# A change to a kernel

A Trainium2 kernel in raw Bass. Each change is traced through the code before it is run; then its result is given, and at the end why.

## The kernel

This version passes the check below. Parts that the changes do not touch are left out, as marked.

~~~python
import concourse.bass as bass
from concourse import mybir
from contextlib import ExitStack
f32 = mybir.dt.float32
f32r = mybir.dt.float32r
i32 = mybir.dt.int32
u32 = mybir.dt.uint32
u8 = mybir.dt.uint8
ALU = mybir.AluOpType
ACT = mybir.ActivationFunctionType
AX = mybir.AxisListType.X
P = 128
SEQ, LEN = 32, 32
TOK = SEQ * LEN
TILES = TOK // P
HALVES = 2
HT = TILES // HALVES
HW = HT * P
BPT = P // LEN
C_EXP, C_PAIRS = 8, 4
C_BLK = C_PAIRS + 1
F_EXP, F_PAIRS = 16, 8
F_BLK = F_PAIRS + 1
F_GROUPS, F_TOPK, F_SCALE = 4, 4, 2.5
HEADS, DH = 16, 64
HB = HEADS // 2
KEYS = LEN + 1
M_EXP, M_FF = 8, 512
M_BLK = M_FF // P
POSN = 2 * LEN - 1
ATT_SCALE = 8.0
MASKED = -1e30
LN_EPS = 1e-5
NORM_EPS = 1e-12
TINY = 2e-38
PAD = 96
C0, F0, Q0 = 0, 2 * C_BLK * P, 2 * C_BLK * P + 2 * F_BLK * P
WCOLS = Q0 + HEADS * DH
V_LNG, V_LNB, V_B1, V_B2, V_GN = 0, 8, 16, 48, 56
V_ROWS = 57
def two_layers(nc, a, out):
    comb_c_dram = nc.dram_tensor("comb_c", [C_EXP, TOK], f32, kind="Internal").ap()
    comb_f_dram = nc.dram_tensor("comb_f", [F_EXP, TOK], f32, kind="Internal").ap()
    gate_m_dram = nc.dram_tensor("gate_m", [M_EXP, TOK], f32, kind="Internal").ap()
    bias_dram = nc.dram_tensor("rel_bias", [HEADS, LEN, LEN], f32, kind="Internal").ap()
    ctx = ExitStack()
    with ctx:
        def sb(name, shape, dt=f32):
            return ctx.enter_context(nc.sbuf_tensor(name, shape, dt))
        def sem(name):
            return ctx.enter_context(nc.semaphore(name))
# ... lines 52 to 65 left out
        base_bias = sb("base_bias", [P, HEADS, LEN])
        v_diag = sb("v_diag", [P, TILES, BPT, DH])
        k_diag = sb("k_diag", [P, SEQ, 2, KEYS])
        ident = sb("ident", [P, P])
        vec_rows = sb("vec_rows", [V_ROWS, P])
        vec = sb("vec", [P, V_ROWS])
        small_rows = sb("small_rows", [SEQ + C_EXP, DH])
        wt_rows = sb("wt_rows", [C_EXP, P])
        wt_T = sb("wt_T", [P, PAD])
        wg_T = sb("wg_T", [P, PAD])
        gk = sb("gk", [P, PAD])
        router_w = sb("router_w", [P, PAD])
        router_b = sb("router_b", [P, M_EXP])
        f_bias = sb("f_bias", [P, F_EXP])
        rp_w1 = sb("rp_w1", [P, P])
        rp_w2 = sb("rp_w2", [P, HEADS])
        rp_b2 = sb("rp_b2", [HEADS, 1])
        rp_T = sb("rp_T", [P, 2, POSN])
        rp_out = sb("rp_out", [HEADS, POSN])
        pos_i = sb("pos_i", [POSN, 1], i32)
        pos = sb("pos", [POSN, 1])
        g_out = sb("g_out", [P, P])
        qk_scale = sb("qk_scale", [P, 2, DH])
        s_dup = sb("s_dup", [P, DH])
        null_b = sb("null_b", [P, HEADS])
        nv_col = sb("nv_col", [P, 1])
        nv_sel = sb("nv_sel", [P, HB, HEADS])
        nv_out = sb("nv_out", [P, P])
        pn_T = sb("pn_T", [P, P])
        mask_u8 = sb("mask_u8", [P, TILES, LEN], u8)
        mask_add = sb("mask_add", [P, TILES, LEN])
        ahead8 = sb("ahead8", [P, 8, 8])
        ahead4 = sb("ahead4", [P, 4, 4])
        iota_i = sb("iota_i", [P, F_EXP], i32)
        iota16 = sb("iota16", [P, F_EXP])
        eps = sb("eps", [P, 1])
        r_z = sb("r_z", [P, TILES, 16])
# ... lines 103 to 120 left out
        rstd = sb("rstd", [P, TILES])
        rp_mv = sb("rp_mv", [POSN, 2, 2])
        rp_st = sb("rp_st", [POSN, 6])
        rp_sd = sb("rp_sd", [POSN, 2])
        n2 = sb("n2", [P, TILES + 1, HEADS])
        rn = sb("rn", [P, TILES + 1, HEADS])
# ... lines 127 to 135 left out
        with nc.sbuf_tensor("arena1", [P, 9216], f32) as arena1:
# ... lines 137 to 143 left out
        early = att_bias[:, :, :, :].rearrange("p t h k -> p (t h k)")
        rp_rows = early[0:POSN, 0:5 * P].rearrange("p (n c) -> p n c", c=P)
        rp_h = early[0:POSN, 5 * P:7 * P].rearrange("p (n c) -> p n c", c=P)
        c_hid = arena1[:, 0:C_BLK * TOK].rearrange("p (b t) -> p b t", t=TOK)
        c_gate = arena1[:, C_BLK * TOK:(C_BLK + C_PAIRS) * TOK].rearrange("p (b t) -> p b t", t=TOK)
# ... lines 149 to 156 left out
        xc_T = arena2[:, 6464:6720].rearrange("p (r c) -> p r c", c=P)
        w2_hi = (w_hi[:, M_EXP * M_FF:WCOLS], w2b_hi[:, :])
        w2_lo = (w_lo[:, M_EXP * M_FF:WCOLS], w2b_lo[:, :])
        f_gate = arena2[:, :].rearrange("p (b t) -> p b t", t=TOK)
        m_gate = arena2[:, :].rearrange("p (b t) -> p b t", t=TOK)
# ... lines 162 to 173 left out
        ps = ctx.enter_context(nc.psum_tensor("ps", [P, 8, 512], f32))
        def bank(n):
            return ps[:, n, :]
        def split_cols(base, blocks, b):
            return lambda w: w[:, base:base + 2 * blocks * P].rearrange(
                "p (g c) -> p g c", g=2)[:, :, b * P:(b + 1) * P]
# ... lines 180 to 182 left out
        CH_F, CH_Q, CH_N = C_BLK, C_BLK + F_BLK, C_BLK + F_BLK + 2
        ld = {n: sem("ld_" + n) for n in (
            "x", "small", "vec", "wc", "wf", "wq", "cd", "fd", "wo", "kv", "gk", "rp", "att", "null",
            "comb_c", "gate_c0", "gate_c1", "comb_f", "gate_f0", "gate_f1", "bias_w", "bias_r", "w1", "w2",
            "gate_mw", "out")}
        m_gate_in = [sem(f"ld_gate_m{e}") for e in range(M_EXP)]
        ready = sem("pool_ready")
        pool_lo = sem("pool_lo")
        pool_mul = sem("pool_mul")
# ... lines 192 to 197 left out
        pool_chain = sem("pool_chain")
# ... lines 199 to 255 left out
        v_var = sem("v_var")
        v_xn = sem("v_xn")
        v_k = sem("v_k")
        v_kv = sem("v_kv")
        v_kd = sem("v_kd")
        v_nv = sem("v_nv")
        v_n2 = sem("v_n2")
        v_red = sem("v_red")
        v_qhat = sem("v_qhat")
        v_bias = sem("v_bias")
        v_max = sem("v_max")
        v_rs = sem("v_rs")
        v_pT = sem("v_pT")
        v_pn = sem("v_pn")
        v_wo = sem("v_wo")
        v_y = sem("v_y")
        v_out = sem("v_out")
        v_chain = sem("v_chain")
        block = ctx.enter_context(nc.Block())
        @block.sync
        def _(sp):
            for s in range(HALVES):
                sp.dma_start(x_tok[:, s * HT:(s + 1) * HT, :],
                             a["x"].rearrange("b s c -> (b s) c").rearrange("(t p) c -> p t c", p=P)
                             [:, s * HT:(s + 1) * HT, :]).then_inc(ld["x"], 16)
            sp.dma_start(wt_rows[:, :], a["L0_cond_wt"]).then_inc(ld["small"], 16)
            sp.dma_start(small_rows[0:SEQ, :], a["cond_64"]).then_inc(ld["small"], 16)
            sp.dma_start(small_rows[SEQ:SEQ + C_EXP, :], a["L0_cond_wg"]).then_inc(ld["small"], 16)
            cview = w_stage[:, C0:C0 + 2 * C_BLK * P].rearrange("p (g c) -> p g c", g=2)
            fview = w_stage[:, F0:F0 + 2 * F_BLK * P].rearrange("p (g c) -> p g c", g=2)
            for view, pre, n, s in ((cview, "L0_cond_", C_PAIRS, "wc"), (fview, "L0_ffn_", F_PAIRS, "wf")):
                for g, name in enumerate(("gate", "up")):
                    sp.dma_start(view[:, g, 0:n * P].rearrange("p (e m) -> p e m", m=DH),
                                 a[pre + "w_" + name].rearrange("e h m -> h e m")).then_inc(ld[s], 16)
                    sp.dma_start(view[:, g, n * P:(n + 1) * P], a[pre + "sw_" + name]).then_inc(ld[s], 16)
            sp.dma_start(c_down[:, 0:C_PAIRS, :], a["L0_cond_w_down"].rearrange("(q e) m c -> (e m) q c", e=2))\
                .then_inc(ld["cd"], 16)
            sp.dma_start(c_down[:, C_PAIRS, :], a["L0_cond_sw_down"]).then_inc(ld["cd"], 16)
            sp.dma_start(w_stage[:, Q0:WCOLS], a["L1_cond_Wq"]).then_inc(ld["wq"], 16)
            sp.dma_start(f_down[:, 0:F_PAIRS, :], a["L0_ffn_w_down"].rearrange("(q e) m c -> (e m) q c", e=2))\
                .then_inc(ld["fd"], 16)
            sp.dma_start(f_down[:, F_PAIRS, :], a["L0_ffn_sw_down"]).then_inc(ld["fd"], 16)
            sp.dma_start(w_kv[:, :], a["L1_cond_Wkv"]).then_inc(ld["kv"], 16)
            sp.dma_start(w_out[:, :, :], a["L1_cond_Wout"].rearrange("(b p) c -> p b c", p=P))\
                .then_inc(ld["wo"], 16)
            sp.wait_ge(v_combT, 1)
            sp.dma_start(comb_c_dram.rearrange("e (t k) -> (e t) k", k=P), comb_T[0:C_EXP * TILES, :])\
                .then_inc(ld["comb_c"], 16)
            sp.wait_ge(ld["comb_c"], 16)
            for s in range(HALVES):
                for e in range(2):
                    sp.dma_start(c_gate[e * DH:(e + 1) * DH, :, s * HW:(s + 1) * HW],
                                 comb_c_dram.rearrange("(q e) k -> e q k", e=2)[e, :, s * HW:(s + 1) * HW]
                                 .partition_broadcast(DH)).then_inc(ld[f"gate_c{s}"], 16)
            sp.wait_ge(v_combT, 2)
            sp.dma_start(comb_f_dram.rearrange("e (t k) -> (e t) k", k=P), comb_T[:, :])\
                .then_inc(ld["comb_f"], 16)
            sp.wait_ge(ld["comb_f"], 16)
            for s in range(HALVES):
                for e in range(2):
                    sp.dma_start(f_gate[e * DH:(e + 1) * DH, :, s * HW:(s + 1) * HW],
                                 comb_f_dram.rearrange("(q e) k -> e q k", e=2)[e, :, s * HW:(s + 1) * HW]
                                 .partition_broadcast(DH)).then_inc(ld[f"gate_f{s}"], 16)
            sp.wait_ge(v_rp, 8)
            row = rp_out[:, 0:LEN]
            skew = bass.AP(row.tensor, row.offset + LEN - 1, [list(row.ap[0]), [-1, LEN], [1, LEN]])
            sp.dma_start(bias_dram, skew).then_inc(ld["bias_w"], 16)
            sp.wait_ge(ld["bias_w"], 16)
            for s in range(BPT):
                sp.dma_start(base_bias[s * LEN:(s + 1) * LEN, :, :], bias_dram.rearrange("h i j -> i h j")).then_inc(ld["bias_r"], 16)
            sp.wait_ge(pool_lo, CH_N)
            sp.wait_ge(act_chunk, CH_N)
            w1_stage = w_stage[:, 0:M_EXP * M_FF].rearrange("p (e f) -> p e f", f=M_FF)
            sp.dma_start(w1_stage, a["L1_ffn_W1"].rearrange("e h f -> h e f")).then_inc(ld["w1"], 16)
            sp.wait_ge(pe_down, 4)
            sp.dma_start(k_tok[:, TILES, :], a["cond_64"][0, :].partition_broadcast(P)).then_inc(ld["null"], 16)
            sp.wait_ge(pool_w1, M_EXP)
            sp.wait_ge(act_w1, M_EXP)
            w2_stage = w_stage[:, 0:M_EXP * M_FF].rearrange("p (e b c) -> p e b c", e=M_EXP, c=P)
            for e in range(M_EXP):
                sp.dma_start(w2_stage[:, e], a["L1_ffn_W2"][e].rearrange("(b p) c -> p b c", p=P))\
                    .then_inc(ld["w2"], 16)
            sp.wait_ge(v_combT, 3)
            sp.dma_start(gate_m_dram.rearrange("e (t k) -> (e t) k", k=P), comb_T[0:M_EXP * TILES, :])\
                .then_inc(ld["gate_mw"], 16)
            sp.wait_ge(ld["gate_mw"], 16)
            for e in range(M_EXP):
                sp.dma_start(m_gate[:, e, :], gate_m_dram[e].partition_broadcast(P)).then_inc(m_gate_in[e], 16)
            for s in range(HALVES):
                sp.wait_ge(v_out, s + 1)
                sp.dma_start(out.rearrange("b s c -> (b s) c").rearrange("(t p) c -> p t c", p=P)
                             [:, s * HT:(s + 1) * HT, :], x_tok[:, s * HT:(s + 1) * HT, :])\
                    .then_inc(ld["out"], 16)
            sp.wait_ge(ld["out"], 32)
        @block.gpsimd
        def _(pool):
            n_chain = [0]
            def link(ins):
                n_chain[0] += 1
                ins.then_inc(pool_chain, 1)
                pool.wait_ge(pool_chain, n_chain[0])
            link(pool.memset(ident[:, :], 0.0))
            pool.affine_select(out=ident[:, :], in_=ident[:, :], compare_op=ALU.not_equal, fill=1.0, base=0,
                               pattern=[[-1, P]], channel_multiplier=1).then_inc(ready, 1)
            pool.memset(g_tok_T, 0.0).then_inc(ready, 1)
            link(pool.memset(gk[:, :], 0.0))
            link(pool.memset(router_w[:, :], 0.0))
            pool.memset(half_neg[:, :], -0.5)
            link(pool.memset(eps_t[:, :], LN_EPS))
            for t, n in ((ahead8, 8), (ahead4, 4)):
                link(pool.memset(t[:, :, :], 0.0))
                pool.affine_select(out=t[:, :, :], in_=t[:, :, :], compare_op=ALU.is_gt, fill=TINY, base=0,
                                   pattern=[[1, n], [-1, n]], channel_multiplier=0).then_inc(ready, 1)
            for t, name, rows in ((0, "L1_ffn_ln_g", 8), (8, "L1_ffn_ln_b", 8), (48, "L1_ffn_b2", 8)):
                pool.dma_start(vec_rows[t:t + rows, :], a[name]).then_inc(ld["vec"], 16)
            pool.dma_start(vec_rows[V_B1:V_B2, :], a["L1_ffn_b1"].rearrange("e (b p) -> (e b) p", p=P))\
                .then_inc(ld["vec"], 16)
            pool.dma_start(vec_rows[V_GN:V_ROWS, :], a["L1_cond_g_norm"].unsqueeze(0)).then_inc(ld["vec"], 16)
            pool.iota(pos_i[:, :], pattern=[[0, 1]], base=LEN - 1, channel_multiplier=-1).then_inc(ready, 1)
            pool.iota(iota_i[:, :], pattern=[[1, F_EXP]], base=0, channel_multiplier=0).then_inc(ready, 1)
            for n, name in enumerate(("w0", "b0", "g0", "b1", "g1")):
                src = a["L1_cond_" + name]
                src = src[0, :] if name == "w0" else src
                pool.dma_start(rp_rows[:, n, :], src.partition_broadcast(POSN)).then_inc(ld["rp"], 16)
            pool.dma_start(rp_w1[:, :], a["L1_cond_w1"]).then_inc(ld["rp"], 16)
            pool.dma_start(rp_w2[:, :], a["L1_cond_w2"]).then_inc(ld["rp"], 16)
            pool.dma_start(rp_b2[:, :], a["L1_cond_b2"].unsqueeze(1)).then_inc(ld["rp"], 16)
            pool.dma_start(gk[:, 0:F_EXP], a["L0_ffn_gate_kernel"]).then_inc(ld["gk"], 16)
            pool.dma_start(f_bias[:, :], a["L0_ffn_gate_bias"].partition_broadcast(P)).then_inc(ld["gk"], 16)
            pool.dma_start(router_w[:, 0:M_EXP], a["L1_ffn_router_W"]).then_inc(ld["gk"], 16)
            pool.dma_start(router_b[:, :], a["L1_ffn_router_b"].partition_broadcast(P)).then_inc(ld["gk"], 16)
            for n, name in enumerate(("q_scale", "k_scale")):
                pool.dma_start(qk_scale[:, n, :], a["L1_cond_" + name].partition_broadcast(P))\
                    .then_inc(ld["att"], 16)
            pool.dma_start(null_b[:, :], a["L1_cond_null_attn_bias"].partition_broadcast(P)).then_inc(ld["att"], 16)
            pool.dma_start(g_out[:, :], a["L1_cond_g_out"].partition_broadcast(P)).then_inc(ld["att"], 16)
            for s in range(BPT):
                pool.dma_start(mask_u8[s * LEN:(s + 1) * LEN, :, :],
                               a["mask_BxS_bf1"].rearrange("(t s) j -> s t j", s=BPT)[s].partition_broadcast(LEN))\
                    .then_inc(ld["att"], 16)
            for h in range(2):
                pool.dma_start(nv_col[h * DH:(h + 1) * DH, :], a["cond_64"][1, :].unsqueeze(1))\
                    .then_inc(ld["att"], 16)
            def split(n):
                pool.wait_ge(act_chunk, n + 1)
                c = chunks[n]
                pool.tensor_tensor(c(w_lo), c(w_stage), c(w_hi).bitcast(f32), ALU.subtract).then_inc(pool_lo, 1)
            for n in range(CH_N):
                split(n)
                if n == C_BLK:
                    pool.memset(k_diag[:, :, :, :], 0.0).then_inc(ready, 1)
                    pool.memset(v_diag[:, :, :, :], 0.0).then_inc(ready, 1)
                    pool.memset(nv_sel[:, :, :], 0.0).then_inc(ready, 1)
                    pool.memset(nv_out[:, :], 0.0).then_inc(ready, 1)
                    pool.memset(pn_T[:, :], 0.0).then_inc(ready, 1)
            for s in range(HALVES):
                pool.wait_ge(ld[f"gate_c{s}"], 32)
                cols = slice(s * HW, (s + 1) * HW)
                for q in (3,):
                    pool.wait_ge(v_hid, C_BLK * s + q + 1)
                    pool.tensor_tensor(c_hid[:, q, cols], c_hid[:, q, cols], c_gate[:, q, cols], ALU.mult)\
                        .then_inc(pool_mul, 1)
            for s in range(HALVES):
                cols = slice(s * HW, (s + 1) * HW)
                pool.wait_ge(ld[f"gate_f{s}"], 32)
                for q in (5, 6, 7):
                    pool.wait_ge(v_hid, 2 * C_BLK + F_BLK * s + q + 1)
                    pool.tensor_tensor(f_hid[:, q, cols], f_hid[:, q, cols], f_gate[:, q, cols], ALU.mult)\
                        .then_inc(pool_mul, 1)
            pool.wait_ge(ld["bias_r"], 16 * BPT)
            for s in range(BPT):
                b = base_bias[s * LEN:(s + 1) * LEN, :, :]
                pool.affine_select(out=b, in_=b, compare_op=ALU.is_ge, fill=MASKED, base=0,
                                   pattern=[[0, HEADS], [-1, LEN]], channel_multiplier=1).then_inc(pool_bias, 1)
                pool.wait_ge(pool_bias, s + 1)
            def rstd_of(n, cols):
                m = cols.stop - cols.start
                link(pool.tensor_tensor(var_e[:, cols], mv[:, cols, 1], eps_t[:, 0:m], ALU.add))
                pool.tensor_tensor(rstd[:, cols], var_e[:, cols], half_neg[:, 0:m], ALU.pow).then_inc(pool_rstd, 1)
            for s in range(HALVES):
                pool.wait_ge(v_var, s + 1)
                rstd_of(s, slice(s * HT, (s + 1) * HT))
            def subtract(t):
                pool.wait_ge(v_max, t + 1)
                pool.tensor_tensor(s_buf[:, t % 2], s_buf[:, t % 2],
                                   smax[:, t % 2, :].unsqueeze(2).broadcast_to([P, HEADS, KEYS]), ALU.subtract)\
                    .then_inc(pool_sub, 1)
            def probs(t):
                pool.wait_ge(v_rs, t + 1)
                if t >= 2:
                    pool.wait_ge(v_pT, t - 1)
                pool.tensor_tensor(p_buf[:, t % 2], e_buf[:, t % 2, :, 0:LEN],
                                   ssum[:, t % 2, :].unsqueeze(2).broadcast_to([P, HEADS, LEN]), ALU.mult)\
                    .then_inc(pool_prob, 1)
            def split_w1(e):
                pool.wait_ge(act_w1, e + 1)
                c = slice(e * M_FF, (e + 1) * M_FF)
                pool.tensor_tensor(w_lo[:, c], w_stage[:, c], w_hi[:, c].bitcast(f32), ALU.subtract)\
                    .then_inc(pool_w1, 1)
            def norms(t):
                pool.wait_ge(v_st, t + 1)
                rstd_of(0, slice(t, t + 1))
                pool.wait_ge(v_st2, t + 1)
                rstd_of(0, slice(t, t + 1))
# ... lines 460 to 470 left out
            def low_input(k):
                pool.wait_ge(act_xe, 2 * (k + 1))
                if k >= 2:
                    pool.wait_ge(pe_m_up, M_BLK * (k - 1))
                pool.tensor_tensor(act_lo[:, (k % 2) * HW:(k % 2 + 1) * HW], x_exp[:, k % 2],
                                   act_hi[:, (k % 2) * HW:(k % 2 + 1) * HW].bitcast(f32), ALU.subtract)\
                    .then_inc(pool_xe, 1)
            def split_w2(e):
                pool.wait_ge(act_w2, e + 1)
                pool.tensor_tensor(w2_lo[e % 2], w_stage[:, e * M_FF:(e + 1) * M_FF], w2_hi[e % 2].bitcast(f32),
                                   ALU.subtract).then_inc(pool_w2, 1)
            low_input(0)
            norms(TILES - 1)
            steps = M_EXP * HALVES
            for k in range(1, steps + 3):
                if k < steps:
                    low_input(k)
                if k % 2 and k // 2 < M_EXP:
                    split_w2(k // 2)
                if k >= 3:
                    j = k - 3
                    pool.wait_ge(v_y, j + 1)
                    if j >= 2:
                        pool.wait_ge(pool_acc, j)
                        pool.tensor_tensor(y_acc[:, j % 2], y_acc[:, j % 2], y_tmp[:, j % 2], ALU.add)\
                            .then_inc(pool_acc, 1)
                    else:
                        pool.tensor_copy(y_acc[:, j % 2], y_tmp[:, j % 2]).then_inc(pool_acc, 1)
        @block.scalar
        def _(act):
            def copy_hi(n):
                act.wait_ge(v_T, n + 1)
                cols = slice(n % 2 * HW, (n % 2 + 1) * HW)
                act.activation(act_hi[:, cols], act_T[:, cols], ACT.Copy).then_inc(act_hi_s, 1)
            def chunk(n):
                act.wait_ge(ld["wc" if n < CH_F else "wf" if n < CH_Q else "wq"], 64 if n < CH_Q else 16)
                act.activation(chunks[n](w_hi), chunks[n](w_stage), ACT.Copy).then_inc(act_chunk, 1)
            chunk(0)
# ... lines 509 to 514 left out
            def gate_copy(u):
                act.wait_ge(pe_up, u + 1)
                if u >= 2:
                    act.wait_ge(v_hid, u - 1)
                act.activation(g_sb[:, u % 2], bank(2 * (u % 2)), ACT.Copy).then_inc(act_g, 1)
            for u in range(2 * C_BLK):
# ... lines 521 to 523 left out
                if u == 5:
                    act.wait_ge(v_rp, 1)
                    act.activation(rp_sd[:, 0:1], rp_mv[:, 0, 1:2], ACT.Sqrt, bias=eps[0:POSN, :])\
                        .then_inc(act_rp, 1)
            chunk(CH_F + 10)
            for s in range(HALVES):
                copy_hi(2 + s)
            act.wait_ge(pe_log, 2)
            act.activation(r_s[:, :, :], bank(4)[:, 0:P].rearrange("p (t e) -> p t e", e=F_EXP), ACT.Sigmoid)\
                .then_inc(act_exp, 1)
            act.wait_ge(v_rp, 2)
            act.activation(rp_h[:, 1, :], rp_h[:, 0, :], ACT.Silu).then_inc(act_rp, 1)
            for u in range(2 * C_BLK, 2 * C_BLK + 2 * F_BLK):
# ... lines 537 to 539 left out
                if u == 2 * C_BLK + 6:
                    act.wait_ge(v_rp, 4)
                    act.activation(rp_sd[:, 1:2], rp_mv[:, 1, 1:2], ACT.Sqrt, bias=eps[0:POSN, :])\
                        .then_inc(act_rp, 1)
                if u == 2 * C_BLK + 8:
# ... lines 545 to 547 left out
            def q_squares(t):
                act.wait_ge(pe_q, t + 1)
                if t >= 2:
                    act.wait_ge(v_red, t - 1)
                act.activation(q_sq[:, t % 2, :], ps[:, 2 * (t % 2):2 * (t % 2) + 2, :].rearrange("p b c -> p (b c)"),
                               ACT.Square).then_inc(act_sq, 1)
                if t == 0:
                    copy_hi(5)
                act.wait_ge(v_red, t + 1)
                act.activation(rn[:, t, :], n2[:, t, :], ACT.Sqrt).then_inc(act_sqrt, 1)
            def q_turned(t):
                act.wait_ge(pe_qT, t + 1)
                act.activation(q_T[:, :, t * P:(t + 1) * P],
                               ps[:, 4 + 2 * (t % 2):6 + 2 * (t % 2), :].rearrange("p b (c k) -> p (b c) k", k=P),
                               ACT.Copy).then_inc(act_qT, 1)
# ... lines 563 to 570 left out
            def att_turned(t):
                act.wait_ge(pe_av, t + 1)
                if t >= 2:
                    act.wait_ge(pe_wo, t - 1)
                act.activation(att_T[:, t % 2].rearrange("p b (s i) -> p b s i", s=BPT),
                               ps[:, 4:6, :].rearrange("p h (s b i) -> p b (h s) i", s=2, b=HB),
                               ACT.Copy).then_inc(act_attT, 1)
            def high_w1(e):
                act.wait_ge(ld["w1"], 16)
                c = slice(e * M_FF, (e + 1) * M_FF)
                act.activation(w_hi[:, c], w_stage[:, c], ACT.Copy).then_inc(act_w1, 1)
            def exps(t):
                act.wait_ge(pool_sub, t + 1)
                if t >= 2:
                    act.wait_ge(pool_prob, t - 1)
                    act.wait_ge(v_pn, t - 1)
                act.activation(e_buf[:, t % 2], s_buf[:, t % 2], ACT.Exp).then_inc(act_pexp, 1)
            def null_turned(t):
                act.wait_ge(pe_pn, t + 1)
                if t >= 1:
                    act.wait_ge(pe_wo, t)
                act.activation(pn_T[0:HEADS, :], bank(7)[0:HEADS, 0:P], ACT.Copy).then_inc(act_pn, 1)
            def out_turned(t):
                act.wait_ge(pe_xcT, t + 1)
                if t >= 2:
                    act.wait_ge(pe_log, 2 + t - 1)
                act.activation(xc_T[:, t % 2, :], bank(7)[:, 0:P], ACT.Copy).then_inc(act_xcT, 1)
                act.activation(act_T[:, t * P:(t + 1) * P], bank(7)[:, P:2 * P], ACT.Copy).then_inc(act_xhT, 1)
            def expert_input(k):
                e, s = divmod(k, HALVES)
                act.wait_ge(act_xhT, TILES if s else HT)
                if k >= 2:
                    act.wait_ge(pool_xe, k - 1)
                act.activation(x_exp[:, k % 2], act_T[:, s * HW:(s + 1) * HW], ACT.Identity,
                               scale=vec[:, V_LNG + e:V_LNG + e + 1], bias=vec[:, V_LNB + e:V_LNB + e + 1])\
                    .then_inc(act_xe, 1)
                if k >= 2:
# ... lines 608 to 623 left out
            def high_w2(e):
                act.wait_ge(ld["w2"], 16 * M_EXP)
                if e >= 2:
                    act.wait_ge(pe_m_down, 2 * (e - 1))
                act.activation(w2_hi[e % 2], w_stage[:, e * M_FF:(e + 1) * M_FF], ACT.Copy).then_inc(act_w2, 1)
            steps = M_EXP * HALVES
            expert_input(1)
            for k in range(steps):
                e = k // HALVES
                if k == 1:
                    act.wait_ge(v_z, 2)
                    act.activation(r_s[:, :, 0:M_EXP], r_z[:, :, 0:M_EXP], ACT.Exp).then_inc(act_exp, 1)
                if k % 2 == 0:
                    high_w2(e)
                for b in range(M_BLK):
                    act.wait_ge(pe_m_up, M_BLK * k + b + 1)
                    if k >= 2:
                        act.wait_ge(v_glo, 2 * (k - 2) + b // 2 + 1)
                    c = V_B1 + e * M_BLK + b
                    act.activation(gelu[:, k % 2, b, :], bank(b), ACT.Gelu, bias=vec[:, c:c + 1])\
                        .then_inc(act_gelu, 1)
                act.wait_ge(act_gelu, M_BLK * (k + 1))
# ... lines 646 to 651 left out
        def _(pe):
            def three(dst, w, x, n=1, first=True, last=True):
                (wh, wl), (xh, xl) = w, x
                pe.matmul(dst, wh, xh, start=first, stop=False)
                pe.matmul(dst, wh, xl, start=False, stop=False)
                return pe.matmul(dst, wl, xh, start=False, stop=last)
            def half_pair(s):
                return act_hi[:, s * HW:(s + 1) * HW], act_lo[:, s * HW:(s + 1) * HW]
            pe.wait_ge(ready, 1)
            pe.wait_ge(ld["small"], 48)
            pe.transpose(bank(7)[:, 0:C_EXP], wt_rows[:, :], ident[0:C_EXP, 0:C_EXP])
# ... lines 663 to 676 left out
            def up_unit(u, base, blocks, s, b, hi_need, lo_need, ch):
                pe.wait_ge(act_hi_s, hi_need)
                pe.wait_ge(v_lo, lo_need)
                pe.wait_ge(pool_lo, ch)
                if u >= 2:
                    pe.wait_ge(act_g, u - 1)
                    pe.wait_ge(v_hid, u - 1)
                for g in range(2):
                    c = slice(base + (g * blocks + b) * P, base + (g * blocks + b + 1) * P)
                    mm = three(bank(2 * (u % 2) + g), (w_hi[:, c], w_lo[:, c]), half_pair(s))
                mm.then_inc(pe_up, 1)
            def turn_gates(n, rows):
                pe.wait_ge(v_comb, n)
                pe.transpose(bank(5)[0:rows, 0:P], comb[:, 0:rows], ident[:, :]).then_inc(pe_comb, 1)
            def rel_turn(n):
                pe.wait_ge(act_rp, 2 * n)
                pe.transpose(bank(7)[:, 256:256 + POSN], rp_h[:, 1, :], ident[0:POSN, 0:POSN]).then_inc(pe_rp, 1)
            for u in range(2 * C_BLK):
                s, b = divmod(u, C_BLK)
                up_unit(u, C0, C_BLK, s, b, s + 1, s + 1, b + 1)
                if u == 5:
                    pe.wait_ge(ld["vec"], 80)
                    pe.transpose(bank(7)[:, 128:128 + V_ROWS], vec_rows[:, :], ident[0:V_ROWS, 0:V_ROWS])\
                        .then_inc(pe_small, 1)
                if u == 6:
                    turn_gates(1, C_EXP * TILES)
            pe.wait_ge(ld["cd"], 32)
            for s in range(HALVES):
                if s == 1:
                    pe.wait_ge(v_small, 4)
                order = (C_PAIRS, 0, 1, 2, 3)
                for n, b in enumerate(order):
                    if b == C_PAIRS:
                        pe.wait_ge(v_hid, C_BLK * (s + 1))
# ... lines 711 to 716 left out
                mm.then_inc(pe_down, 1)
            pe.wait_ge(ld["gk"], 64)
            for t in range(TILES):
                pe.wait_ge(v_T, 2 + t // HT + 1)
                mm = pe.matmul(bank(4)[:, t * F_EXP:t * F_EXP + PAD], act_T[:, t * P:(t + 1) * P], gk[:, :],
                               start=True, stop=True)
            mm.then_inc(pe_log, 1)
            for j in range(2 * F_BLK):
# ... lines 725 to 729 left out
                if j == 3:
                    pe.wait_ge(v_rp, 3)
                    pe.matmul(bank(7)[0:POSN, 320:448], rp_T[:, 0, :], rp_w1[:, :], start=True, stop=True)\
                        .then_inc(pe_rp, 1)
                if j == 9:
# ... lines 735 to 741 left out
            def turn_tiles(s):
                pe.wait_ge(v_xn, s + 1)
                for t in range(HT):
                    mm = pe.transpose(bank(4 + s)[:, t * P:(t + 1) * P], xn_tok[:, s * HT + t, :], ident[:, :])
                mm.then_inc(pe_xT, 1)
# ... lines 747 to 766 left out
            def kv_rows(s):
                pe.wait_ge(ld["kv"], 16)
                pe.wait_ge(v_T, 4 + s + 1)
                for t in range(HT):
                    cols = slice((s * HT + t) * P, (s * HT + t + 1) * P)
                    mm = pe.matmul(bank(6 + s)[:, t * P:(t + 1) * P], act_T[:, cols], w_kv[:, :],
                                   start=True, stop=True)
                mm.then_inc(pe_kv, 1)
# ... lines 775 to 787 left out
            def q_turn(t):
                pe.wait_ge(v_qhat, t + 1)
                if t == 0:
                    pe.wait_ge(v_T, 5)
                if t == 1:
                    pe.wait_ge(v_kv, 1)
                if t >= 2:
                    pe.wait_ge(act_qT, t - 1)
                for b in range(HB):
                    mm = pe.transpose(bank(4 + 2 * (t % 2) + b // 4)[:, (b % 4) * P:(b % 4 + 1) * P],
                                      q_hat[:, t % 2, b * P:(b + 1) * P], ident[:, :])
                mm.then_inc(pe_qT, 1)
# ... lines 800 to 816 left out
            def scores(t):
                pe.wait_ge(act_qT, TILES)
                if t >= 2:
                    pe.wait_ge(v_max, t - 1)
                pe.wait_ge(v_kd, 1)
                for b in range(HB):
                    for s in range(BPT):
                        mm = pe.matmul(ps[s * LEN:(s + 1) * LEN, 2 * (t % 2) + b // 4,
                                          (b % 4) * 2 * KEYS:(b % 4 + 1) * 2 * KEYS],
                                       q_T[:, b, t * P + s * LEN:t * P + (s + 1) * LEN],
                                       k_diag[:, t * BPT + s].rearrange("p u k -> p (u k)"), start=True, stop=True)
                mm.then_inc(pe_sim, 1)
            def null_turn(t):
                pe.wait_ge(v_pn, t + 1)
                if t >= 2:
                    pe.wait_ge(act_xhT, t - 1)
                pe.transpose(bank(7)[0:HEADS, 0:P], p_null[:, t % 2, :], ident[:, :]).then_inc(pe_pn, 1)
            def out_turn(t):
                pe.wait_ge(act_pn, min(t + 2, TILES))
                pe.wait_ge(v_xc, t + 1)
                pe.transpose(bank(7)[:, 0:P], xc[:, t, :], ident[:, :])
                pe.wait_ge(v_xh, t + 1)
                pe.transpose(bank(7)[:, P:2 * P], xh_tok[:, t % 2, :], ident[:, :]).then_inc(pe_xcT, 1)
            def route(t):
                pe.wait_ge(act_xhT, t + 1)
                pe.wait_ge(act_pn, min(t + 3, TILES))
                pe.matmul(bank(7)[:, 256 + t * M_EXP:256 + t * M_EXP + PAD], xc_T[:, t % 2, :], router_w[:, :],
                          start=True, stop=True).then_inc(pe_log, 1)
            def values(t):
                pe.wait_ge(v_pT, t + 1)
                if t >= 1:
                    pe.wait_ge(act_attT, t)
                for s in range(BPT):
                    for h in range(2):
                        mm = pe.matmul(ps[h * DH:(h + 1) * DH, 4 + s // 2,
                                          (s % 2) * HB * LEN:(s % 2 + 1) * HB * LEN],
                                       v_diag[:, t, s, :],
                                       pT_buf[:, t % 2].rearrange("p (b u) i -> p u b i", u=2)[:, h],
                                       start=True, stop=True)
                mm.then_inc(pe_av, 1)
            def project(t):
                pe.wait_ge(act_attT, t + 1)
                pe.wait_ge(act_pn, t + 1)
                if t >= 1:
                    pe.wait_ge(v_wo, t)
                for b in range(HB):
                    pe.matmul(bank(6)[:, 0:P], att_T[:, t % 2, b, :], w_out[:, b, :], start=(b == 0), stop=False)
                pe.matmul(bank(6)[:, 0:P], pn_T[:, :], nv_out[:, :], start=False, stop=True).then_inc(pe_wo, 1)
# ... lines 865 to 876 left out
            def m_up(k):
                e = k // HALVES
                pe.wait_ge(pool_xe, k + 1)
                r = k % 2
                x = act_hi[:, r * HW:(r + 1) * HW], act_lo[:, r * HW:(r + 1) * HW]
                for b in range(M_BLK):
                    if k >= 1:
                        pe.wait_ge(act_gelu, M_BLK * (k - 1) + b + 1)
                    if k == 0:
                        pe.wait_ge(v_max, TILES)
                    c = slice(e * M_FF + b * P, e * M_FF + (b + 1) * P)
                    three(bank(b), (w_hi[:, c], w_lo[:, c]), x).then_inc(pe_m_up, 1)
# ... lines 889 to 922 left out
        def _(dve):
            n_chain = [0]
            def link(ins):
                n_chain[0] += 1
                ins.then_inc(v_chain, 1)
                dve.wait_ge(v_chain, n_chain[0])
            def turned(s, src, base, scale=None, lo=True):
                cols = slice(s * HW, (s + 1) * HW)
                if scale is None:
                    dve.tensor_copy(act_T[:, cols], src).then_inc(v_T, 1)
                else:
                    dve.tensor_scalar(act_T[:, cols], src, scale, None, ALU.mult).then_inc(v_T, 1)
                if lo:
                    dve.wait_ge(v_T, base + s + 1)
                    dve.wait_ge(act_hi_s, base + s + 1)
                    dve.tensor_tensor(act_lo[:, cols], act_T[:, cols], act_hi[:, cols].bitcast(f32), ALU.subtract)\
                        .then_inc(v_lo, 1)
# ... lines 940 to 942 left out
            dve.wait_ge(pe_small, 1)
            dve.wait_ge(ready, 2)
            dve.tensor_copy(wt_T[:, 0:C_EXP], bank(7)[:, 0:C_EXP]).then_inc(v_small, 1)
            dve.tensor_copy(g_tok_T[0:DH, :].rearrange("p (b i) -> p b i", i=LEN),
# ... lines 947 to 952 left out
            def c_unit(u):
                s, b = divmod(u, C_BLK)
                dve.wait_ge(act_g, u + 1)
                if u >= 2:
                    dve.wait_ge(v_hid, u - 1)
                link(dve.scalar_tensor_tensor(g_lk[:, u % 2], g_sb[:, u % 2], 0.01, g_sb[:, u % 2], ALU.mult, ALU.max))
                dve.tensor_tensor(c_hid[:, b, s * HW:(s + 1) * HW], g_lk[:, u % 2], bank(2 * (u % 2) + 1), ALU.mult)\
                    .then_inc(v_hid, 1)
            z, e8 = r_z[:, :, 0:8], r_s[:, :, 0:8]
            def bc(x, n=8):
                return x.unsqueeze(2).broadcast_to([P, TILES, n])
            def rank8(v):
                big = r_big[:, :].rearrange("p (t e f) -> p t e f", e=8, f=8)
                link(dve.tensor_tensor(big, v.unsqueeze(2).broadcast_to([P, TILES, 8, 8]),
                                       v.unsqueeze(3).broadcast_to([P, TILES, 8, 8]), ALU.subtract))
                link(dve.tensor_tensor(big, big, ahead8[:, :, :].unsqueeze(1).broadcast_to([P, TILES, 8, 8]),
                                       ALU.is_ge))
                link(dve.tensor_reduce(r_rank[:, :, 0:8], big, AX, ALU.add))
# ... lines 971 to 979 left out
            c_unit(1)
            dve.wait_ge(ready, 6)
            rank8(e8)
            c_unit(2)
# ... lines 984 to 990 left out
            def rp_norm(n, sig):
                dve.wait_ge(act_rp, sig)
                link(dve.reciprocal(rp_sd[:, n:n + 1], rp_sd[:, n:n + 1]))
                link(dve.tensor_scalar(rp_h[:, 0, :], rp_h[:, 0, :], rp_mv[:, n, 0:1], rp_sd[:, n:n + 1],
                                       ALU.subtract, ALU.mult))
                dve.tensor_tensor(rp_h[:, 0, :], rp_h[:, 0, :], rp_rows[:, 2 + 2 * n, :], ALU.mult).then_inc(v_rp, 1)
            dve.wait_ge(ld["rp"], 128)
            dve.tensor_copy(iota16[:, :], iota_i[:, :])
            link(dve.tensor_copy(pos[:, :], pos_i[:, :]))
# ... lines 1000 to 1006 left out
            dve.wait_ge(pe_small, 2)
            dve.tensor_copy(vec[:, :], bank(7)[:, 128:128 + V_ROWS]).then_inc(v_small, 1)
            dve.wait_ge(pe_comb, 1)
            dve.tensor_copy(comb_T[0:64, :], bank(5)[0:64, 0:P]).then_inc(v_combT, 1)
# ... lines 1011 to 1024 left out
            def f_unit(u):
                s, b = divmod(u, F_BLK)
                n = 2 * C_BLK + u
                dve.wait_ge(act_g, n + 1)
                dve.tensor_tensor(f_hid[:, b, s * HW:(s + 1) * HW], g_sb[:, n % 2], bank(2 * (n % 2) + 1), ALU.mult)\
                    .then_inc(v_hid, 1)
            f_unit(0)
            f_unit(1)
            dve.wait_ge(act_exp, 2)
            dve.wait_ge(ld["gk"], 64)
            link(dve.tensor_tensor(r_s[:, :, :], r_s[:, :, :], f_bias[:, :].unsqueeze(1).broadcast_to([P, TILES, 16]),
                                   ALU.add))
# ... lines 1037 to 1048 left out
            dve.wait_ge(pe_rp, 1)
            dve.tensor_copy(rp_T[:, 0, :], bank(7)[:, 256:256 + POSN]).then_inc(v_rp, 1)
            big4 = r_big[:, 0:P].rearrange("p (t e f) -> p t e f", e=4, f=4)
            link(dve.tensor_tensor(big4, ma.unsqueeze(2).broadcast_to([P, TILES, 4, 4]),
# ... lines 1053 to 1086 left out
            for u in range(8, 16):
                f_unit(u)
                if u == 10:
                    dve.wait_ge(pe_rp, 3)
                    dve.tensor_copy(rp_T[:, 1, :], bank(7)[:, 256:256 + POSN]).then_inc(v_rp, 1)
                if u == 13:
                    dve.wait_ge(pe_rp, 4)
# ... lines 1094 to 1107 left out
            def norm_stats(s):
                dve.wait_ge(pe_down, 2 + s + 1)
                xs = x_tok[:, s * HT:(s + 1) * HT, :].rearrange("p t c -> p (t c)")
                link(dve.tensor_tensor(xs, xs, bank(6 + s), ALU.add))
                for t in range(HT):
                    ins = dve.bn_stats(st6[:, s, t, :], x_tok[:, s * HT + t, :])
                link(ins)
                for t in range(HT):
                    ins = dve.bn_aggr(mv[:, s * HT + t, :], st6[:, s, t, :])
                ins.then_inc(v_var, 1)
            def normed(s):
                dve.wait_ge(pool_rstd, s + 1)
                for t in range(s * HT, (s + 1) * HT):
                    ins = dve.tensor_scalar(xn_tok[:, t, :], x_tok[:, t, :], mv[:, t, 0:1], rstd[:, t:t + 1],
                                            ALU.subtract, ALU.mult)
                ins.then_inc(v_xn, 1)
            dve.wait_ge(ld["att"], 160)
            dve.wait_ge(ready, 11)
            for h in range(2):
                rows = slice(h * DH, (h + 1) * DH)
# ... lines 1128 to 1135 left out
            normed(0)
            dve.wait_ge(pool_bias, BPT)
            def biases(tiles):
                for t in tiles:
                    ins = dve.tensor_tensor(att_bias[:, t, :, 0:LEN], base_bias[:, :, :],
                                            mask_add[:, t, :].unsqueeze(1).broadcast_to([P, HEADS, LEN]), ALU.add)
                ins.then_inc(v_bias, 1)
# ... lines 1143 to 1152 left out
            def keys_and_values(s):
                dve.wait_ge(pe_kv, s + 1)
                kv = bank(6 + s).rearrange("p (t c) -> p t c", c=P)
                dve.tensor_copy(k_tok[:, s * HT:(s + 1) * HT, :], kv[:, :, 0:DH])
                for q in range(BPT):
                    rows = slice(q * LEN, (q + 1) * LEN)
                    ins = dve.tensor_copy(v_diag[rows, s * HT:(s + 1) * HT, q, :], kv[rows, :, DH:P])
                if s == 1:
                    ins.then_inc(v_kv, 1)
# ... lines 1162 to 1203 left out
            def scored(t):
                dve.wait_ge(pe_sim, t + 1)
                if t >= 2:
                    dve.wait_ge(act_pexp, t - 1)
                if t == 0:
                    dve.wait_ge(pe_qT, TILES)
                link(dve.tensor_tensor(s_buf[:, t % 2].rearrange("p (g h) k -> p g (h k)", g=2),
                                       ps[:, 2 * (t % 2):2 * (t % 2) + 2, 0:8 * KEYS],
                                       att_bias[:, t].rearrange("p (g h) k -> p g (h k)", g=2), ALU.add))
                dve.tensor_reduce(smax[:, t % 2, :], s_buf[:, t % 2], AX, ALU.max).then_inc(v_max, 1)
            def summed(t):
                dve.wait_ge(act_pexp, t + 1)
                if t >= 2:
                    dve.wait_ge(pool_prob, t - 1)
                link(dve.tensor_reduce(ssum[:, t % 2, :], e_buf[:, t % 2], AX, ALU.add))
                dve.reciprocal(ssum[:, t % 2, :], ssum[:, t % 2, :]).then_inc(v_rs, 1)
                dve.wait_ge(v_rs, t + 1)
                if t >= 2:
                    dve.wait_ge(pe_pn, t - 1)
                dve.tensor_tensor(p_null[:, t % 2, :], e_buf[:, t % 2, :, LEN], ssum[:, t % 2, :], ALU.mult)\
                    .then_inc(v_pn, 1)
            def turned_probs(t):
                dve.wait_ge(pool_prob, t + 1)
                if t >= 2:
                    dve.wait_ge(pe_av, t - 1)
                dve.transpose(pT_buf[:, t % 2].rearrange("p h k -> p (h k)"),
                              p_buf[:, t % 2].rearrange("p h k -> p (h k)")).then_inc(v_pT, 1)
            def projected(t):
                dve.wait_ge(pe_wo, t + 1)
                link(dve.bn_stats(st6[:, 0, 0, :], bank(6)[:, 0:P]))
                dve.bn_aggr(mv[:, t, :], st6[:, 0, 0, :]).then_inc(v_st, 1)
            def att_normed(t):
                dve.wait_ge(pool_rstd, 2 + 2 * t + 1)
                dve.tensor_scalar(xc[:, t, :], bank(6)[:, 0:P], mv[:, t, 0:1], rstd[:, t:t + 1],
                                  ALU.subtract, ALU.mult).then_inc(v_wo, 1)
                dve.wait_ge(v_wo, t + 1)
                dve.tensor_tensor(xc[:, t, :], xc[:, t, :], g_out[:, :], ALU.mult).then_inc(v_xc, 1)
                dve.wait_ge(v_xc, t + 1)
                link(dve.bn_stats(st6[:, 0, 1, :], xc[:, t, :]))
                dve.bn_aggr(mv[:, t, :], st6[:, 0, 1, :]).then_inc(v_st2, 1)
            def input_normed(t):
                dve.wait_ge(pool_rstd, 2 + 2 * t + 2)
                if t >= 2:
                    dve.wait_ge(pe_xcT, t - 1)
                dve.tensor_scalar(xh_tok[:, t % 2, :], xc[:, t, :], mv[:, t, 0:1], rstd[:, t:t + 1],
                                  ALU.subtract, ALU.mult).then_inc(v_xh, 1)
# ... lines 1250 to 1270 left out
            def split_gelu(k, half):
                b = slice(2 * half, 2 * half + 2)
                dve.wait_ge(act_gelu, M_BLK * k + 2 * half + 2)
                if k >= 2:
                    dve.wait_ge(pe_m_down, k - 1)
                if half == 0:
                    dve.tensor_copy(g_hi[:, k % 2, b, :], gelu[:, k % 2, b, :]).then_inc(v_ghi, 1)
                    dve.wait_ge(v_ghi, k + 1)
                else:
                    dve.wait_ge(act_ghi, k + 1)
                dve.tensor_tensor(g_lo[:, k % 2, b, :], gelu[:, k % 2, b, :], g_hi[:, k % 2, b, :].bitcast(f32),
                                  ALU.subtract).then_inc(v_glo, 1)
# ... lines 1283 to 1320 left out
_INS = ['x', 'cond_64', 'mask_BxS_bf1', 'L0_cond_wt', 'L0_cond_wg', 'L0_cond_w_gate', 'L0_cond_w_up',
# ... lines 1322 to 1327 left out
def kernel(**inputs):
# ... lines 1329 to 1334 left out
    for name in _INS:
# ... lines 1336 to 1339 left out
        views[name] = nc.dram_tensor(f"in_{name}", v.shape, _mybir.dt.from_np(v.dtype), kind="ExternalInput").ap()
    out = nc.dram_tensor("out_0", (SEQ, LEN, P), f32, kind="ExternalOutput").ap()
# ... lines 1342 to 1345 left out
~~~

## The check

Each version is built for the chip and then run in the instruction-level simulator with its race detector on. The run must end, and the outputs must be finite and agree with the reference within bounds. A version can fail by a data race, a semaphore race, a deadlock, NaN or inf, wrong values, a read of memory that it has not written, or a refusal by the build. The simulator fills memory that was never written with NaN and refuses most reads of bytes that still belong to an earlier tile. The race detector takes semaphore waits and drains, with what follows from them, as order. Queue order serves between TensorE's matmuls and transposes, except in the row-tile case below; on another engine it does not order a compute instruction's write after an earlier compute instruction's read, whatever the distance. It also counts as data races, when nothing orders them, two engines on one PSUM bank and 32-partition quadrant, reads included; two matmuls from different row tiles of one tiling mode into one bank and quadrant; and two Pool instructions in which different Q7 cores both read or both write the same 16 partitions, the cores being counted from each operand's start partition. A wait on an engine's compute instruction covers its earlier compute instructions. Most reads of SBUF or PSUM bytes last written under another tensor's name are refused, padding included.

## Change 1, to the kernel above

~~~diff
--- before.py
+++ after.py
@@ -298,6 +298,35 @@
             sp.dma_start(w_kv[:, :], a["L1_cond_Wkv"]).then_inc(ld["kv"], 16)
             sp.dma_start(w_out[:, :, :], a["L1_cond_Wout"].rearrange("(b p) c -> p b c", p=P))\
                 .then_inc(ld["wo"], 16)
+            for t, name, rows in ((0, "L1_ffn_ln_g", 8), (8, "L1_ffn_ln_b", 8), (48, "L1_ffn_b2", 8)):
+                sp.dma_start(vec_rows[t:t + rows, :], a[name]).then_inc(ld["vec"], 16)
+            sp.dma_start(vec_rows[V_B1:V_B2, :], a["L1_ffn_b1"].rearrange("e (b p) -> (e b) p", p=P))\
+                .then_inc(ld["vec"], 16)
+            sp.dma_start(vec_rows[V_GN:V_ROWS, :], a["L1_cond_g_norm"].unsqueeze(0)).then_inc(ld["vec"], 16)
+            for n, name in enumerate(("w0", "b0", "g0", "b1", "g1")):
+                src = a["L1_cond_" + name]
+                src = src[0, :] if name == "w0" else src
+                sp.dma_start(rp_rows[:, n, :], src.partition_broadcast(POSN)).then_inc(ld["rp"], 16)
+            sp.dma_start(rp_w1[:, :], a["L1_cond_w1"]).then_inc(ld["rp"], 16)
+            sp.dma_start(rp_w2[:, :], a["L1_cond_w2"]).then_inc(ld["rp"], 16)
+            sp.dma_start(rp_b2[:, :], a["L1_cond_b2"].unsqueeze(1)).then_inc(ld["rp"], 16)
+            sp.wait_ge(ready, 3)
+            sp.dma_start(gk[:, 0:F_EXP], a["L0_ffn_gate_kernel"]).then_inc(ld["gk"], 16)
+            sp.dma_start(f_bias[:, :], a["L0_ffn_gate_bias"].partition_broadcast(P)).then_inc(ld["gk"], 16)
+            sp.dma_start(router_w[:, 0:M_EXP], a["L1_ffn_router_W"]).then_inc(ld["gk"], 16)
+            sp.dma_start(router_b[:, :], a["L1_ffn_router_b"].partition_broadcast(P)).then_inc(ld["gk"], 16)
+            for n, name in enumerate(("q_scale", "k_scale")):
+                sp.dma_start(qk_scale[:, n, :], a["L1_cond_" + name].partition_broadcast(P))\
+                    .then_inc(ld["att"], 16)
+            sp.dma_start(null_b[:, :], a["L1_cond_null_attn_bias"].partition_broadcast(P)).then_inc(ld["att"], 16)
+            sp.dma_start(g_out[:, :], a["L1_cond_g_out"].partition_broadcast(P)).then_inc(ld["att"], 16)
+            for s in range(BPT):
+                sp.dma_start(mask_u8[s * LEN:(s + 1) * LEN, :, :],
+                               a["mask_BxS_bf1"].rearrange("(t s) j -> s t j", s=BPT)[s].partition_broadcast(LEN))\
+                    .then_inc(ld["att"], 16)
+            for h in range(2):
+                sp.dma_start(nv_col[h * DH:(h + 1) * DH, :], a["cond_64"][1, :].unsqueeze(1))\
+                    .then_inc(ld["att"], 16)
             sp.wait_ge(v_combT, 1)
             sp.dma_start(comb_c_dram.rearrange("e (t k) -> (e t) k", k=P), comb_T[0:C_EXP * TILES, :])\
                 .then_inc(ld["comb_c"], 16)
@@ -366,36 +395,8 @@
                 link(pool.memset(t[:, :, :], 0.0))
                 pool.affine_select(out=t[:, :, :], in_=t[:, :, :], compare_op=ALU.is_gt, fill=TINY, base=0,
                                    pattern=[[1, n], [-1, n]], channel_multiplier=0).then_inc(ready, 1)
-            for t, name, rows in ((0, "L1_ffn_ln_g", 8), (8, "L1_ffn_ln_b", 8), (48, "L1_ffn_b2", 8)):
-                pool.dma_start(vec_rows[t:t + rows, :], a[name]).then_inc(ld["vec"], 16)
-            pool.dma_start(vec_rows[V_B1:V_B2, :], a["L1_ffn_b1"].rearrange("e (b p) -> (e b) p", p=P))\
-                .then_inc(ld["vec"], 16)
-            pool.dma_start(vec_rows[V_GN:V_ROWS, :], a["L1_cond_g_norm"].unsqueeze(0)).then_inc(ld["vec"], 16)
             pool.iota(pos_i[:, :], pattern=[[0, 1]], base=LEN - 1, channel_multiplier=-1).then_inc(ready, 1)
             pool.iota(iota_i[:, :], pattern=[[1, F_EXP]], base=0, channel_multiplier=0).then_inc(ready, 1)
-            for n, name in enumerate(("w0", "b0", "g0", "b1", "g1")):
-                src = a["L1_cond_" + name]
-                src = src[0, :] if name == "w0" else src
-                pool.dma_start(rp_rows[:, n, :], src.partition_broadcast(POSN)).then_inc(ld["rp"], 16)
-            pool.dma_start(rp_w1[:, :], a["L1_cond_w1"]).then_inc(ld["rp"], 16)
-            pool.dma_start(rp_w2[:, :], a["L1_cond_w2"]).then_inc(ld["rp"], 16)
-            pool.dma_start(rp_b2[:, :], a["L1_cond_b2"].unsqueeze(1)).then_inc(ld["rp"], 16)
-            pool.dma_start(gk[:, 0:F_EXP], a["L0_ffn_gate_kernel"]).then_inc(ld["gk"], 16)
-            pool.dma_start(f_bias[:, :], a["L0_ffn_gate_bias"].partition_broadcast(P)).then_inc(ld["gk"], 16)
-            pool.dma_start(router_w[:, 0:M_EXP], a["L1_ffn_router_W"]).then_inc(ld["gk"], 16)
-            pool.dma_start(router_b[:, :], a["L1_ffn_router_b"].partition_broadcast(P)).then_inc(ld["gk"], 16)
-            for n, name in enumerate(("q_scale", "k_scale")):
-                pool.dma_start(qk_scale[:, n, :], a["L1_cond_" + name].partition_broadcast(P))\
-                    .then_inc(ld["att"], 16)
-            pool.dma_start(null_b[:, :], a["L1_cond_null_attn_bias"].partition_broadcast(P)).then_inc(ld["att"], 16)
-            pool.dma_start(g_out[:, :], a["L1_cond_g_out"].partition_broadcast(P)).then_inc(ld["att"], 16)
-            for s in range(BPT):
-                pool.dma_start(mask_u8[s * LEN:(s + 1) * LEN, :, :],
-                               a["mask_BxS_bf1"].rearrange("(t s) j -> s t j", s=BPT)[s].partition_broadcast(LEN))\
-                    .then_inc(ld["att"], 16)
-            for h in range(2):
-                pool.dma_start(nv_col[h * DH:(h + 1) * DH, :], a["cond_64"][1, :].unsqueeze(1))\
-                    .then_inc(ld["att"], 16)
             def split(n):
                 pool.wait_ge(act_chunk, n + 1)
                 c = chunks[n]
~~~

### Trace

**Step 1. The hunks.**
- Hunk 1 (`block.sync`, after the `w_out` load) adds 27 DMAs on SP and one `sp.wait_ge(ready, 3)`. Destinations are `vec_rows`, `rp_rows` (a view of `att_bias`), `rp_w1`, `rp_w2`, `rp_b2`, `gk`, `f_bias`, `router_w`, `router_b`, `qk_scale`, `null_b`, `g_out`, `mask_u8` and `nv_col`. Semaphores are `ld["vec"]`, `ld["rp"]`, `ld["gk"]` and `ld["att"]`.
- Hunk 2 (`block.gpsimd`) removes the same 27 DMAs from Pool. The memsets, affine_selects and the two iotas stay in their order. No PSUM bank and no shape is touched.

**Step 2. Are the DMA counts unchanged?**
- `vec`: the loop gives 3, then `V_B1:V_B2` and `V_GN:V_ROWS`, so 5 × 16 = 80. PE waits for 80.
- `rp`: five rows plus `rp_w1`, `rp_w2`, `rp_b2`, so 8 × 16 = 128. DVE waits `ld["rp"], 128`.
- `gk`: 4 × 16 = 64. PE and DVE wait for 64.
- `att`: 2 + 1 + 1 + 4 + 2 = 10, so 160. DVE waits for 160.

Every printed wait takes the full total. No subset of DMAs can meet it, so completion order among the 16 engines does not matter. The Trainium skill's DMA page says only the full increment means that the data landed, and these waits ask for just that.

**Step 3. Does `ready >= 3` cover the memsets under `gk` and `router_w`?**
`gk[:, 0:F_EXP]` is written by DMA over `link(pool.memset(gk[:, :], 0.0))`, and `router_w[:, 0:M_EXP]` over its own memset. A DMA landing first would be wiped out. Counting `ready` by hand:
- The ident `affine_select` gives 1.
- `pool.memset(g_tok_T, 0.0)` gives 2.
- The `gk` memset is linked: it increments `pool_chain` and Pool waits. The `router_w` memset does likewise. `half_neg` is bare, `eps_t` linked.
- Loop trip one: `ahead8` memset linked, then its affine_select gives 3.
- Trip two: `ahead4` gives 4. The iotas give 5 and 6. The five later memsets at `n == C_BLK` give 7 to 11.

So the third increment belongs to the `ahead8` affine_select, issued only after Pool itself waited on the chain past both memsets. SP at `ready >= 3` therefore sees both complete. A wait of 2 would have missed them; 3 does not.

**Step 4. Can another increment meet that wait?**
All printed `ready` increments come from Pool. The third instruction starts after `link` waits that cover the first two by the check's rule that a wait on an instruction covers its earlier ones. The fourth increment follows a link on the `ahead4` memset, which again covers the third. Value 3 is thus reached by exactly one increment, and no race on the semaphore arises.

**Step 5. Do the DMAs placed before that wait have an earlier writer?**
The first thirteen go to `vec_rows`, `rp_rows`, `rp_w1`, `rp_w2` and `rp_b2`. No printed Pool instruction writes `vec_rows` or the `rp_w*` tensors. `rp_rows` is `early[0:POSN, 0:5 * P]` of `att_bias`, whose other printed writer is DVE in `biases`, placed after the `rp_norm` work and after `dve.wait_ge(ld["rp"], 128)`. That order is on the reader's side and stays.

Might the memset of `g_tok_T` lie on the same bytes, its declaration being left out? DVE later writes `g_tok_T[0:DH, :]` after only `pe_small >= 1` and `ready >= 2`, before its `ld["rp"]` wait. An overlap with `rp_rows` would be a race in the version that passes. The declarations of `half_neg` and `eps_t` are also left out and are not guessed at.

**Step 6. The DMAs after the wait.**
`f_bias`, `router_b`, `qk_scale`, `null_b`, `g_out`, `mask_u8` and `nv_col` are tensors of their own, without a printed memset. The `nv_sel` and `nv_out` memsets are other names. First readers sit behind `ld["gk"] >= 64` or `ld["att"] >= 160`, for instance `link(dve.tensor_tensor(r_s..., f_bias...` after its `ld["gk"]` wait.

**Step 7. Can SP block for ever?**
SP reaches `ready, 3` after loads that wait on nothing. Pool reaches the third increment through only its own `pool_chain` waits, so this ends. The next SP wait is `v_combT, 1`. DVE signals that at the `comb_T[0:64, :]` copy, which comes after `ld["rp"], 128` and after `pe_small, 2`, which needs `ld["vec"], 80`. Had the block been put below `sp.wait_ge(v_combT, 1)`, this would be a cycle. It is above, so all 27 are issued before SP stops there. The `ld["gk"]` wait of PE stands after `pe_down` and is likewise fed from above.

**Step 8. Is each transfer legal on SP?**
The DMA page of the Trainium skill ties casts and accumulates to GpSimd, while plain copies may go from SP. None accumulates. The fp32 tiles take parameter tensors, and `cond_64` was already loaded by SP into an f32 tile. The open case is `mask_u8`: the DRAM dtype is `_mybir.dt.from_np(v.dtype)`, and the conversion of `v` is in left-out lines of `kernel`. A boolean mask passed as bytes needs no cast; the printed lines do not settle this, though a one-byte tile suggests that the mask is stored that way.

Shapes: sources with `partition_broadcast` repeat only the source. Destinations step partitions in dim 0 alone. `mask_u8[s*32:(s+1)*32, :, :]` is [32, 8, 32], with 8 runs of 32 bytes per partition, far below 65,535 descriptors. `nv_col[0:64, :]` is [64, 1]. Each destination names an element once, and the two halves of `nv_col` and the four slices of `mask_u8` are disjoint.

**Step 9. Pool after the removal.**
The `ahead4` affine_select is now next to `iota(pos_i)`, then `iota(iota_i)`. All start at partition 0, so core k holds the same 16 partitions in each, and their destinations are distinct. The removed DMAs had no waits, so no order among Pool's compute instructions went with them. `split(0)` still waits `act_chunk >= 1`.

**Step 10. Weighing.**
Counts, positions and readers agree. The riskiest new access is the SP write of `gk[:, 0:F_EXP]` against Pool's memset of `gk`, closed by `sp.wait_ge(ready, 3)` together with the `link` on that memset. What remains is the unseen dtype of the mask under the hardware DGE and the unseen view declarations. The forecast is that the version passes.

Verdict before the run: it passes the check (chance of passing: 93 in 100).

### Result

The version passed the check.

## Why change 1 passed

A near version failed with a data race:

~~~text
RaceCondition: Single-core race (core 0)
WRITE(gk) without proper synchronization with prior op WRITE(gk) which is Pool instruction #9, but this WRITE is only synchronized with Pool instructions through #4. The current op is SDMA packets on HWDGE queue of SP (qSPDynamicHW) engines 0,1,2,3,4,5,6,7,8,9,10,11,12,13,14,15 (#33 on engine 0).
Prior Instruction I-159 :  PL Memset out=[dt.float32@gk_set:[[96, 128], [1, 96]]] mode=Const constant=0  update:S[pool_chain]++1
[cut]
~~~

From that version to this one:

~~~diff
--- before.py
+++ after.py
@@ -311,4 +311,5 @@
             sp.dma_start(rp_w2[:, :], a["L1_cond_w2"]).then_inc(ld["rp"], 16)
             sp.dma_start(rp_b2[:, :], a["L1_cond_b2"].unsqueeze(1)).then_inc(ld["rp"], 16)
+            sp.wait_ge(ready, 3)
             sp.dma_start(gk[:, 0:F_EXP], a["L0_ffn_gate_kernel"]).then_inc(ld["gk"], 16)
             sp.dma_start(f_bias[:, :], a["L0_ffn_gate_bias"].partition_broadcast(P)).then_inc(ld["gk"], 16)
~~~

Moving the loads from Pool to SP breaks their order behind Pool's memsets. In the kernel before the change, `link(pool.memset(gk[:, :], 0.0))` and `link(pool.memset(router_w[:, :], 0.0))` made Pool wait on `pool_chain` before it issued the DMAs into the same tensors. On SP that wait orders nothing, and `sp.wait_ge(ready, 3)` replaces it.

By the code, the ident affine_select brings `ready` to 1 and the `g_tok_T` memset to 2. Then come the two linked memsets, and the `ahead8` affine_select brings it to 3. That instruction is issued only after Pool's waits on both memsets, so the value 3 covers them.

The near version differs by that one line. Its message names WRITE(gk) on SP's hardware queue against Pool instruction #9, a `Memset` of `gk_set` with `update:S[pool_chain]++1`, and says that the DMA is synchronized with Pool only through #4. The rule comes from the message: a DMA's write to bytes that another engine's memset also writes needs synchronization with that memset. `router_w` would likely have been the next pair (not run).

All 27 moved DMAs keep their semaphores, so the totals stay 80, 128, 64 and 160. The block stands above `sp.wait_ge(v_combT, 1)`, so SP issues them before it blocks there.

The trace in hindsight. The forecast was right. Steps 3 and 4 decided it: they count `ready` to 3 past both linked memsets, the place where the near version raced. Step 5 has one false statement, on `att_bias`: "whose other printed writer is DVE in `biases`". `rp_h` is a view of `att_bias` too, written by DVE in `rp_norm` and by ACT with Silu; it takes columns 5 * P to 7 * P, clear of `rp_rows` at 0 to 5 * P, so the conclusion stands. The totals 27, 13, 80, 128, 64 and 160 recount correctly. Step 5 on the `g_tok_T` declaration and step 8 on the mask's dtype rested on left-out lines; the pass settles both for this check, with no race reported and the build accepting the SP load of `mask_u8`.

To carry over. When DMAs move from the engine that clears their destination to another queue, check that the new queue waits on a semaphore value reached only after every such clear has completed, and that the moved block stands above any wait that depends on its data.
